# A change to a kernel

A Trainium2 kernel in raw Bass. Each change is traced through the code before it is run; then its result is given, and at the end why.

## The reference

~~~python
import numpy as np
import jax
import jax.numpy as jnp
def _softmax(x, axis=-1):
    return jax.nn.softmax(x, axis=axis)
def _gelu(x):
    return jax.nn.gelu(x, approximate=True)
def _silu(x):
    return jax.nn.silu(x)
def _sigmoid(x):
    return jax.nn.sigmoid(x)
def _layernorm(x, axis=-1, eps=1e-05):
    m = jnp.mean(x, axis=axis, keepdims=True)
    v = jnp.var(x, axis=axis, keepdims=True)
    return (x - m) / jnp.sqrt(v + eps)
def _scatter_add(tgt, idx, src, axis=0):
    return tgt.at[idx].add(src)
def _segment_sum(src, seg, n):
    return jax.ops.segment_sum(src, seg, n)
kernel_name = 'mk_adj_resnorm_d1_adj_r2_442dab'
def setup_inputs(seed: int=0):
    np.random.seed(seed)
    _w = jnp.asarray
    def _rec_inputs():
        import jax
        import jax.numpy as jnp
        _gk = jax.random.key(seed)
        x = -9.806e-05 + 1 * jax.random.normal(jax.random.fold_in(_gk, 1), (4096, 128), jnp.float32)
        _a = jax.random.bernoulli(jax.random.fold_in(_gk, 2), 0.000976562, (4096, 4096))
        _a = jnp.logical_or(_a, jnp.swapaxes(_a, -1, -2))
        _a = jnp.logical_or(_a, jnp.eye(4096, dtype=bool))
        adj = _a.astype(jnp.int32)
        return (x, adj)
    x, adj = _rec_inputs()
    def _L0_gnn_setup():
        import jax, jax.numpy as jnp
        import numpy as np
        NEG_INF = -9000000000000000.0
        LEAKY_SLOPE = 0.2
        key = jax.random.key(seed)
        k1, k2, k3, k4 = jax.random.split(key, 4)
        N, dim = (2048, 128)
        hidden = jax.random.normal(k1, (N, dim), dtype=jnp.float32)
        adj = jax.random.randint(k2, (N, N), 0, 5)
        W = jax.random.normal(k3, (4, dim), dtype=jnp.float32) * (1.0 / np.sqrt(dim))
        b = jax.random.normal(k4, (4,), dtype=jnp.float32) * 0.01
        return {'hidden': hidden, 'adj': adj, 'W': W, 'b': b}
    _L0_gnn_all = _L0_gnn_setup()
    _L0_gnn_in = {k: v for k, v in _L0_gnn_all.items() if k in ('W', 'b')}
    del _L0_gnn_all
    return {'x': x, 'adj': adj, 'L0_gnn_W': _L0_gnn_in['W'], 'L0_gnn_b': _L0_gnn_in['b']}
def reference(x, adj, L0_gnn_W, L0_gnn_b):
    import jax
    import jax.numpy as jnp
    def _L0_gnn_ref(hidden, adj, W, b):
        import jax, jax.numpy as jnp
        import numpy as np
        NEG_INF = -9000000000000000.0
        LEAKY_SLOPE = 0.2
        hw = hidden[None, :, :] * W[:, None, :]
        e = jnp.einsum('knd,md->knm', hw, hidden) + b[:, None, None]
        e = jax.nn.leaky_relu(e, negative_slope=LEAKY_SLOPE)
        neg = jnp.asarray(NEG_INF, dtype=e.dtype)
        alpha = jnp.where(adj == 1, e[0], neg)
        alpha = jnp.where(adj == 2, e[1], alpha)
        alpha = jnp.where(adj == 3, e[2], alpha)
        alpha = jnp.where(adj == 4, e[3], alpha)
        alpha = jax.nn.softmax(alpha, axis=-1)
        return alpha @ hidden
    x = _layernorm(x + _L0_gnn_ref(x, adj, L0_gnn_W, L0_gnn_b), axis=-1)
    return x
_drawn_inputs = setup_inputs
def setup_inputs(seed=0):
    import zlib
    import numpy as np
    out = dict(_drawn_inputs(seed))
    spreads = {}
    factors = {'L0_gnn_b': 50.318}
    for name, (base, spread) in spreads.items():
        noise = np.random.default_rng([zlib.crc32(name.encode()), seed]).standard_normal(out[name].shape)
        drawn = base * np.exp(spread * noise) if base else spread * noise
        out[name] = jnp.asarray(drawn.astype(out[name].dtype))
    for name, factor in factors.items():
        out[name] = (out[name] * factor).astype(out[name].dtype)
    return out
~~~

## The kernel

This version passes the check below. Parts that the changes do not touch are left out, as marked.

~~~python
import concourse.bass as bass
from concourse import mybir
from contextlib import ExitStack
P = 128
BANK = 512
SLOPE = 0.2
EPS = 1e-5
NEG = -9000000000000000.0
BIG = 2.0 ** 63
X_SCALE = 16.0
XW_SCALE = 64.0
PROB_SCALE = 4096.0
SCORE_SCALE = X_SCALE * XW_SCALE
KINK = 1.0 / SLOPE - 1.0
TINY_SUM = 1e-30
FLAG_SCORE = 1e15
FLAG_PART = 32768.0
UNITS = 8
TURNED = 2
UNITS_T = UNITS - TURNED
EXPS = UNITS_T // 2 + TURNED % 2
def graph_attention(nc, x_d, adj_d, w_d, b_d, out_d):
    f32, f16, bf16, i32 = mybir.dt.float32, mybir.dt.float16, mybir.dt.bfloat16, mybir.dt.int32
    ALU, ACT, AX = mybir.AluOpType, mybir.ActivationFunctionType, mybir.AxisListType
    N, D = x_d.shape
    HEADS = w_d.shape[0]
    TILES = N // P
    PAIRS = TILES // 2
    HALF = 2 * BANK
    QUARTERS = N // HALF
    BLOCKS = BANK // P
# ... lines 32 to 36 left out
    with ctx:
        def sb(name, shape, dt):
            return ctx.enter_context(nc.sbuf_tensor(name, shape, dt))
        def ps(name, shape, dt):
            return ctx.enter_context(nc.psum_tensor(name, shape, dt))
        def sem(name):
            return ctx.enter_context(nc.semaphore(name))
# ... lines 44 to 51 left out
        relu = sb("relu", [P, 2, HALF], f32)
        probs = sb("probs", [P, 2, N], f32)
        probT_hi = sb("probT_hi", [P, 4, BANK], f16)
        probT_lo = sb("probT_lo", [P, 4, BANK], f16)
        turn = sb("turn", [P, 2, 2 * TURNED * BANK], f16)
        turned = sb("turned", [P, 2, 2 * TURNED * BLOCKS, P], f16)
        ident = sb("ident", [P, P], f32)
        ident_mask = sb("ident_mask", [P, P], bf16)
# ... lines 60 to 63 left out
        kink_bias = sb("kink_bias", [P, 1], f32)
        chunk_max = sb("chunk_max", [P, 2, QUARTERS], f32)
        row_max = sb("row_max", [P, TILES], f32)
        max_part = sb("max_part", [P, 2], f32)
        max_kink = sb("max_kink", [P, 2], f32)
        shift = sb("shift", [P, 2], f32)
        part_sum = sb("part_sum", [P, 1], f32)
        started = sb("started", [P, 1], f32)
        inv_sum = sb("inv_sum", [P, 2], f32)
        y_hi = sb("y_hi", [P, 2, D], f32)
        y = sb("y", [P, 2, D], f32)
        stats = sb("stats", [P, 2, 6], f32)
        mean_var = sb("mean_var", [P, 2, 2], f32)
        var_eps = sb("var_eps", [P, 2], f32)
        rstd = sb("rstd", [P, 2], f32)
        warm = sb("warm", [P, 1], f32)
        minus_half = sb("minus_half", [P, 1], f32)
        normed = sb("normed", [P, 2, D], f32)
# ... lines 82 to 92 left out
        trans_ps = work_ps[:, 0:3, :]
# ... lines 94 to 115 left out
        masked_ready = sem("masked_ready")
        relu_ready = sem("relu_ready")
        leaky_ready = sem("leaky_ready")
        last_leaky_ready = sem("last_leaky_ready")
        max_part_ready = sem("max_part_ready")
        max_kink_ready = sem("max_kink_ready")
        shift_ready = sem("shift_ready")
        probs_ready = sem("probs_ready")
        turn_exp_ready = sem("turn_exp_ready")
        turned_in = [sem(f"turned_in{s}") for s in range(2)]
        transposed = sem("transposed")
        high_ready = sem("high_ready")
        low_ready = sem("low_ready")
# ... lines 129 to 135 left out
        eps_added = sem("eps_added")
        rstd_ready = sem("rstd_ready")
        norm_ready = sem("norm_ready")
        stored = [sem(f"stored{s}") for s in range(2)]
# ... lines 140 to 161 left out
        block = ctx.enter_context(nc.Block())
        def back(r, lag):
            return (r - lag) // UNITS, (r - lag) % UNITS
        def back_t(j, r, lag):
            for i in range(2):
                off, u = back(r, lag - 2 + i)
                if isinstance(j, int) and 2 * j + off == i:
                    return off, u
            off, u = back(r, lag)
            return (-2 * TILES, u) if first(2 * j + off, 2) else (off, u)
        def back_0(j, r, lag):
            off, u = back(r, lag - 2)
            if isinstance(j, int) and 2 * j + off == 0:
                return off, u
            off, u = back(r, lag)
            return (-2 * TILES, u) if first(2 * j + off) else (off, u)
        def bank(i, g):
            return (UNITS * i + g) % 3
        def wait_bank(eng, i, g):
            if first(i):
                eng.wait_ge(xT_split, 3 if g < 2 else 4)
                eng.wait_ge(xwT_split, 3 if g < 2 else 4)
            if UNITS * i + g >= 3:
                eng.wait_ge(low_ready, UNITS * i + g - 2)
        def probT_slot(i, g):
            return (UNITS_T * i + g - TURNED) % 4
        def wait_probT(eng, i, g):
            k = UNITS_T * i + g - TURNED - 4
            if k >= 0:
                t = k % UNITS_T
                eng.wait_ge(mixed, UNITS * (k // UNITS_T) + t + (2 if t == UNITS_T - 1 else 1))
        def is_last(tile):
            return isinstance(tile, int) and tile == TILES - 1
        def exists(tile):
            return not isinstance(tile, int) or 0 <= tile < TILES
        def first(tile, n=1):
            return isinstance(tile, int) and tile < n
        def over_pairs(eng, pair, peeled, drained=2):
            for j in range(peeled):
                pair(j)
# ... lines 202 to 205 left out
        def written_out(pair, drained=2):
            for j in range(PAIRS + drained):
                pair(j)
        def set_up_ps(c):
            return work_ps[:, 2 * (c % 2):2 * (c % 2) + 2, :].rearrange("p a b -> p (a b)")
        def settled(eng):
            eng.sem_inc(passed, 1)
        WARM_UP = 8
        KEEP_WARM = 4
        HEAD = 1
        HEAD_RELU_LAG = 2
        HEAD_MASKED_LAG = 3
        MASKED_LAG = 2
        RELU_LAG = 3
        EXP_LAG = 10
        LAST_LEAKY_LAG = 11
        T_LAG = 13
        TURN_EXP_LAG = T_LAG - 1
        HI_LAG = T_LAG
        LO_LAG = T_LAG + 1
        MIX_LAG = T_LAG + 2
        NORM_LAG = MIX_LAG + 22
        X_RANGE_AT = (5, 9, 13)
        RANGE_FLAGS_AT = (2, 4, 5, 6)
        FLAGS_AT = (6, 7, 8, 12, 13)
        @block.sync
        def _(sp):
            n = TILES // QUARTERS
            for c in range(QUARTERS):
                sp.dma_start(x[:, n * c:n * c + n, :], x_rows[:, n // 2 * c:n // 2 * c + n // 2, :, :]).then_inc(x_loaded[c], 16)
                if c == 1:
                    sp.dma_start(adj[:, 0, 0:N // 2], adj_rows[0, :, 0, 0:N // 2]).then_inc(adj_begun[0], 16)
            sp.dma_start(adj[:, 0, N // 2:N], adj_rows[0, :, 0, N // 2:N]).then_inc(adj_loaded[0], 16)
            sp.dma_start(adj[:, 1, 0:N // 2], adj_rows[1, :, 0, 0:N // 2]).then_inc(adj_begun[1], 16)
            sp.dma_start(adj[:, 1, N // 2:N], adj_rows[1, :, 0, N // 2:N]).then_inc(adj_loaded[1], 16)
            STORE_LAG = 6
            TURN_LAG = 3
            def pair(j):
                for s in range(2):
                    i = 2 * j + s
                    if exists(i) and not first(i, 2):
                        sp.wait_ge(mask_ready, QUARTERS * i - QUARTERS)
                        sp.dma_start(adj[:, s, :], adj_rows[s, :, bass.ds(j, 1), :]).then_inc(adj_loaded[s], 16)
                    k = i - STORE_LAG
                    if exists(k):
                        store(k, j - 3, s)
                    if exists(i - TURN_LAG):
                        turn_tile(i - TURN_LAG, 1 - s)
            def turn_tile(k, s):
                if not first(k, 2):
                    sp.wait_ge(mixed, UNITS * k - UNITS)
                    settled(sp)
                sp.wait_ge(low_ready, UNITS * k + TURNED)
                settled(sp)
                sp.dma_start_transpose(turned[:, s, :, :], turn[:, s, :]).then_inc(turned_in[s], 16)
            def store(k, a, s):
                sp.wait_ge(norm_ready, k + 1)
                settled(sp)
                sp.dma_start(out_rows[s, :, bass.ds(a, 1), :], normed[:, s, :]).then_inc(stored[s], 16)
            over_pairs(sp, pair, peeled=3, drained=3)
            sp.wait_ge(flag_ready, 1)
            general = sp.value_load(flag_word[0:1, 0:1], min_val=0, max_val=1)
            for s in range(2):
# ... lines 269 to 278 left out
        def _(pool):
# ... lines 280 to 288 left out
            def make_mask(i, s, c):
                cols = slice(HALF * c, HALF * c + HALF)
                if first(i, 2) and c < 2:
                    pool.wait_ge(adj_begun[s], 16)
                elif c == 0 or first(i, 2):
                    pool.wait_ge(adj_loaded[s], 8 * (i - s) + 16)
                if not first(i, 2):
                    pool.wait_ge(masked_ready, QUARTERS * i - 2 * QUARTERS + c + 1)
                settled(pool)
                nc.gpsimd.tensor_scalar(mask[:, s, cols], adj[:, s, cols], -1.0, BIG,
                                        ALU.add, ALU.mult).then_inc(mask_ready, 1)
            def leaky(i, s, c):
                width = HALF if c < QUARTERS - 1 else BANK
                part = probs[:, s, HALF * c:HALF * c + width]
                pool.wait_ge(relu_ready, QUARTERS * i + c + 1)
                nc.gpsimd.tensor_tensor(part, part, relu[:, c % 2, 0:width], ALU.add).then_inc(leaky_ready, 1)
            def deviation(i, s):
                pool.wait_ge(eps_added, i + 1)
                nc.gpsimd.tensor_tensor(rstd[:, s:s + 1], var_eps[:, s:s + 1], minus_half[:, :],
                                        ALU.pow).then_inc(rstd_ready, 1)
            for c in range(QUARTERS):
                make_mask(0, 0, c)
            def pair(j):
                for s in range(2):
                    i = 2 * j + s
                    for c in range(QUARTERS):
                        if exists(i) and not first(i, HEAD):
                            leaky(i, s, c)
                        if c == 1 and exists(i - 3):
                            deviation(i - 3, 1 - s)
                        if exists(i + 1):
                            make_mask(i + 1, 1 - s, c)
            for j in range(3):
                pair(j)
            with pool.Fori(3, PAIRS - 1) as j:
                pair(j)
            for j in range(PAIRS - 1, PAIRS + 1):
                pair(j)
            deviation(TILES - 1, 1)
            pool.wait_ge(flag_ready, 1)
            general = pool.value_load(flag_word[0:1, 0:1], min_val=0, max_val=1)
            with pool.If(general > 0):
                for s in range(2):
                    pool.wait_ge(stored[s], 16 * PAIRS)
                with pool.Fori(0, TILES) as t:
                    pool.wait_ge(g_var, t + 1)
                    settled(pool)
                    nc.gpsimd.tensor_scalar(var_eps[:, 0:1], mean_var[:, 0, 1:2], EPS, None,
# ... lines 337 to 347 left out
        def _(pe):
# ... lines 349 to 413 left out
                    nc.tensor.matmul(out, ident_mask[:, :], mask[:, 0, cols], start=False, stop=True)\
                        .then_inc(scores_ready, 1)
            def transposes(j, r):
                off, g = back_t(j, r, T_LAG)
                i = 2 * j + off
                if not exists(i) or g < TURNED:
                    return
                pe.wait_ge(probs_ready, EXPS * i + g // 2 - TURNED // 2 + 1)
                wait_bank(pe, i, g)
                for k in range(BLOCKS):
                    m = g * BANK + k * P
                    last = nc.tensor.transpose(trans_ps[:, bank(i, g), P * k:P * k + P], probs[:, off % 2, m:m + P],
                                               ident[:, :])
                last.then_inc(transposed, 1)
            def mix(j, r):
                off, g = back_t(j, r, MIX_LAG)
                i = 2 * j + off
                if exists(i) and g >= TURNED:
                    if g == TURNED and not first(i):
                        pe.wait_ge(y_ready, i)
                    mix_unit(i, g)
                    n = g - (UNITS - 3 if is_last(i) else UNITS - 2)
                    if 0 <= n < TURNED:
                        mix_turned(i, off % 2, n)
            def mix_block(m, hi, lo, begin, end):
                nc.tensor.matmul(mixed_ps[:, 0:2 * D + 1], hi, xparts[:, m, 0:2 * D + 1], start=begin,
                                 stop=False, skip_group_check=True)
                return nc.tensor.matmul(mixed_ps[:, D:2 * D + 1], lo, xparts[:, m, D:2 * D + 1], start=False,
                                        stop=end, skip_group_check=True)
# ... lines 443 to 454 left out
            def mix_turned(i, s, g):
                if g == 0:
                    pe.wait_ge(turned_in[s], 8 * (i - s) + 16)
                for k in range(BLOCKS):
                    m = g * BLOCKS + k
                    last = mix_block(m, turned[:, s, m, :], turned[:, s, TURNED * BLOCKS + m, :],
                                     False, not is_last(i) and m == TURNED * BLOCKS - 1)
                last.then_inc(mixed, 1)
            def pair(j):
                for r in range(2 * UNITS):
                    if isinstance(j, int) and j == 2 and r == 0:
                        pe.wait_ge(xwT_split, QUARTERS)
                    scores(j, r)
                    if isinstance(j, int) and j == 0 and r in (1, 3):
                        make_xT(2 + r // 2)
                    transposes(j, r)
                    if isinstance(j, int) and j == PAIRS and r == 10:
                        pe.wait_ge(flag_cleared, 1)
                        pe.wait_ge(flag_local, 1)
                        nc.tensor.transpose(score_ps[:, 0, 0:P], flag_wide[:, :], ident[:, :]).then_inc(flag_turned, 1)
                    mix(j, r)
# ... lines 476 to 511 left out
        def _(act):
# ... lines 513 to 545 left out
            def do_head_relu(j, r):
# ... lines 547 to 557 left out
                nc.scalar.activation(relu[:, c % 2, :], score_ps[:, c % 2, :], ACT.Relu,
                                     bias=relu_bias[:, :], scale=KINK).then_inc(relu_ready, 1)
            def do_relu(j, r):
                off, u = back(r, RELU_LAG)
                i = 2 * j + off
                if u % 2 or first(i, HEAD) or not exists(i):
                    return
                q = QUARTERS * i + u // 2
                c = u // 2
                act.wait_ge(masked_ready, q + 1)
                if c >= 2 or not first(i, HEAD + 1):
                    act.wait_ge(leaky_ready, QUARTERS * (i - HEAD) + c - 1)
                if c == 1 and not first(i, HEAD + 1):
                    act.wait_ge(last_leaky_ready, i - HEAD)
                nc.scalar.activation(relu[:, c % 2, :], probs[:, off % 2, HALF * c:HALF * c + HALF], ACT.Relu,
                                     bias=relu_bias[:, :], scale=KINK).then_inc(relu_ready, 1)
            def do_exp(j, r):
                off, u = back(r, EXP_LAG)
                i = 2 * j + off
                if u % 2 or not exists(i):
                    return
                if first(i):
                    if u == 0:
                        exp_chunk(i, off % 2, 0)
                    if u < UNITS - 2:
                        exp_chunk(i, off % 2, u // 2 + 1)
                else:
                    exp_chunk(i, off % 2, u // 2)
            def wait_leaky(i, c):
                act.wait_ge(shift_ready, i + 1)
                if first(i, HEAD):
                    act.wait_ge(masked_ready, QUARTERS * i + c + 1)
                else:
                    act.wait_ge(leaky_ready, QUARTERS * (i - HEAD) + c + 1)
                    if c == QUARTERS - 1:
                        act.wait_ge(last_leaky_ready, i - HEAD + 1)
            def exp_chunk(i, s, c):
                cols = slice(max(HALF * c, TURNED * BANK), HALF * c + HALF)
                if cols.start >= cols.stop:
                    return
                wait_leaky(i, c)
                part = probs[:, s, cols]
                nc.scalar.activation(part, part, ACT.Exp, bias=shift[:, s:s + 1],
                                     scale=1.0 / SCORE_SCALE).then_inc(probs_ready, 1)
            def do_turn_exp(j, r):
                off, g = back_t(j, r, TURN_EXP_LAG)
                i = 2 * j + off
                if g >= TURNED or not exists(i):
                    return
                s = off % 2
                wait_leaky(i, 0)
                wait_bank(act, i, g)
                nc.scalar.activation(trans_ps[:, bank(i, g), :], probs[:, s, g * BANK:g * BANK + BANK], ACT.Exp,
                                     bias=shift[:, s:s + 1], scale=1.0 / SCORE_SCALE).then_inc(turn_exp_ready, 1)
            def do_high(j, r):
                off, g = back_t(j, r, HI_LAG)
                i = 2 * j + off
                if not exists(i):
                    return
                s = off % 2
                if g < TURNED:
                    act.wait_ge(turn_exp_ready, TURNED * i + g + 1)
                    if not first(i, 2):
                        act.wait_ge(turned_in[s], 8 * (i - s))
                    out = turn[:, s, g * BANK:g * BANK + BANK]
                else:
                    act.wait_ge(transposed, UNITS_T * i + g - TURNED + 1)
                    wait_probT(act, i, g)
                    out = probT_hi[:, probT_slot(i, g), :]
                nc.scalar.activation(out, trans_ps[:, bank(i, g), :], ACT.Copy,
                                     scale=PROB_SCALE).then_inc(high_ready, 1)
            def pair(j):
                for r in range(2 * UNITS):
                    do_head_relu(j, r)
                    do_turn_exp(j, r)
                    do_high(j, r)
                    do_relu(j, r)
                    do_exp(j, r)
                    if isinstance(j, int) and j == 0 and r == 9:
                        xwT_high(2)
                        xwT_high(3)
                    if isinstance(j, int) and j == 0 and r in (3, 5):
                        xT_high(2 + r // 4)
                    if isinstance(j, int) and j == 0 and r == 7:
                        x_high(3)
# ... lines 643 to 661 left out
        def _(dve):
# ... lines 663 to 665 left out
            def split_xT(c):
                cols = slice(HALF * c, HALF * c + HALF)
                dve.wait_ge(xT_hi_ready, c + 1)
                nc.vector.scalar_tensor_tensor(out=xT_lo[:, cols], in0=set_up_ps(c), scalar=X_SCALE,
                                               in1=xT_hi[:, cols], op0=ALU.mult, op1=ALU.subtract)\
                    .then_inc(xT_split, 1)
# ... lines 672 to 678 left out
            def do_x_low(c):
                rows = slice(TILES // QUARTERS * c, TILES // QUARTERS * (c + 1))
                dve.wait_ge(xparts_hi, c + 1)
                nc.vector.scalar_tensor_tensor(out=xparts[:, rows, 0:D], in0=x[:, rows, :], scalar=X_SCALE,
                                               in1=xparts[:, rows, D:2 * D], op0=ALU.mult, op1=ALU.subtract)\
                    .then_inc(xparts_ready, 1)
# ... lines 685 to 699 left out
            nc.vector.tensor_scalar(relu_bias[:, :], b_all[:, 0:1], KINK * SLOPE * SCORE_SCALE, None,
                                    ALU.mult).then_inc(bias_ready, 1)
            do_x_low(1)
            split_xwT(0)
            split_xT(1)
            do_x_low(2)
            split_xwT(1)
            def do_low(j, r):
                off, g = back_t(j, r, LO_LAG)
                i = 2 * j + off
                if not exists(i):
                    return
                dve.wait_ge(high_ready, UNITS * i + g + 1)
                s = off % 2
                if g < TURNED:
                    if not first(i, 2):
                        dve.wait_ge(turned_in[s], 8 * (i - s))
                    hi = turn[:, s, g * BANK:g * BANK + BANK]
                    lo = turn[:, s, (TURNED + g) * BANK:(TURNED + g) * BANK + BANK]
                else:
                    wait_probT(dve, i, g)
                    hi, lo = probT_hi[:, probT_slot(i, g), :], probT_lo[:, probT_slot(i, g), :]
                nc.vector.scalar_tensor_tensor(out=lo, in0=trans_ps[:, bank(i, g), :], scalar=PROB_SCALE,
                                               in1=hi, op0=ALU.mult, op1=ALU.subtract).then_inc(low_ready, 1)
            def max_of(i, s, c):
                return chunk_max[:, s, c:c + 1] if c < QUARTERS - 1 else row_max[:, bass.ds(i, 1)]
# ... lines 726 to 767 left out
                    in1=mask[:, s, HALF * c:HALF * c + HALF],
                    scale=1.0, scalar=chunk_max[:, s, c - 1:c] if c else -3e38, op0=ALU.add, op1=ALU.max,
                    accum_out=max_of(i, s, c)).then_inc(masked_ready, 1)
            def do_last_leaky(j, r):
                off, u = back(r, LAST_LEAKY_LAG)
                i = 2 * j + off
                if u or first(i, HEAD) or not exists(i):
                    return
                dve.wait_ge(relu_ready, QUARTERS * i + QUARTERS)
                part = probs[:, off % 2, N - BANK:N]
                nc.vector.tensor_tensor(part, part, relu[:, 1, BANK:HALF], ALU.add).then_inc(last_leaky_ready, 1)
            def do_max(j, r, step):
                off, u = back(r, MASKED_LAG + (6, 7)[step])
                i = 2 * j + off
                if u or first(i, HEAD) or not exists(i):
                    return
                s = off % 2
                m = row_max[:, bass.ds(i, 1)]
                if step == 0:
                    dve.wait_ge(masked_ready, QUARTERS * i + QUARTERS)
                    if first(i, HEAD + 1):
                        dve.wait_ge(bias_ready, 3)
                    nc.vector.tensor_scalar(max_part[:, s:s + 1], m, -1.0 / SCORE_SCALE, None,
                                            ALU.mult).then_inc(max_part_ready, 1)
                    nc.vector.tensor_scalar(max_kink[:, s:s + 1], m, -KINK / SCORE_SCALE, kink_bias[:, :],
                                            ALU.mult, ALU.add).then_inc(max_kink_ready, 1)
                else:
                    dve.wait_ge(max_part_ready, i - HEAD + 1)
                    dve.wait_ge(max_kink_ready, i - HEAD + 1)
                    nc.vector.tensor_scalar(shift[:, s:s + 1], max_kink[:, s:s + 1], 0.0, max_part[:, s:s + 1],
                                            ALU.min, ALU.add).then_inc(shift_ready, 1)
            def do_tail(j, r, step):
                off, u = back_0(j, r, MIX_LAG + (8, 8, 8, 10, 10, 11)[step])
                i = 2 * j + off
                if u or not exists(i):
                    return
                s = off % 2
                if step == 0:
                    dve.wait_ge(mixed, UNITS * i + UNITS)
                    nc.vector.reciprocal(inv_sum[:, s:s + 1], mixed_ps[:, 2 * D:2 * D + 1]).then_inc(inv_ready, 1)
                elif step == 1:
                    dve.wait_ge(inv_ready, i + 1)
                    nc.vector.scalar_tensor_tensor(out=y_hi[:, s, :], in0=mixed_ps[:, D:2 * D],
                                                   scalar=inv_sum[:, s:s + 1],
                                                   in1=x[:, bass.ds(i, 1), :].rearrange("p a d -> p (a d)"),
                                                   op0=ALU.mult, op1=ALU.add).then_inc(y_hi_ready, 1)
                elif step == 2:
                    dve.wait_ge(y_hi_ready, i + 1)
                    if not first(i, 2):
                        dve.wait_ge(norm_ready, i - 1)
                    nc.vector.scalar_tensor_tensor(out=y[:, s, :], in0=mixed_ps[:, 0:D],
                                                   scalar=inv_sum[:, s:s + 1], in1=y_hi[:, s, :],
                                                   op0=ALU.mult, op1=ALU.add).then_inc(y_ready, 1)
                elif step == 3:
                    dve.wait_ge(y_ready, i + 1)
                    nc.vector.bn_stats(stats[:, s, :], y[:, s, :]).then_inc(stats_ready, 1)
                elif step == 4:
                    dve.wait_ge(stats_ready, i + 1)
                    settled(dve)
                    nc.vector.bn_aggr(mean_var[:, s, :], stats[:, s, :]).then_inc(var_ready, 1)
                else:
                    dve.wait_ge(var_ready, i + 1)
                    nc.vector.tensor_scalar(var_eps[:, s:s + 1], mean_var[:, s, 1:2], EPS, None,
                                            ALU.add).then_inc(eps_added, 1)
            def do_norm(j, r):
                for i, slot in ((TILES - 2, -2), (2 * j + back(r, NORM_LAG)[0], 0)):
                    off, u = back(r, NORM_LAG + slot)
                    if u or 2 * j + off != i or not exists(i) or (slot == 0 and i == TILES - 2):
                        continue
                    s = i % 2
                    dve.wait_ge(rstd_ready, i + 1)
                    if not first(i, 2):
                        dve.wait_ge(stored[s], 8 * (i - s))
                    nc.vector.tensor_scalar(normed[:, s, :], y[:, s, :], mean_var[:, s, 0:1], rstd[:, s:s + 1],
                                            ALU.subtract, ALU.mult).then_inc(norm_ready, 1)
            def do_range_flags(step):
                n = QUARTERS
                if step == 0:
                    nc.vector.tensor_scalar(w_limit[:, 0:1], w_scaled[:, :], 1.0 / FLAG_PART, None,
                                            ALU.mult).then_inc(flag_step, 1)
                    dve.wait_ge(flag_step, n + 1)
                    nc.vector.tensor_scalar(flag_scaled[:, 0:n], flag_parts[:, 0:n], X_SCALE / FLAG_PART, None,
                                            ALU.mult).then_inc(flag_step, 1)
                elif step == 1:
                    dve.wait_ge(flag_step, n + 2)
# ... lines 853 to 883 left out
            def pair(j):
                for r in range(2 * UNITS):
                    do_tail(j, r, 0)
                    do_head_masked(j, r)
                    do_low(j, r)
                    do_tail(j, r, 1)
                    do_tail(j, r, 2)
                    do_tail(j, r, 3)
                    do_norm(j, r)
                    do_masked(j, r)
                    do_tail(j, r, 5)
                    do_max(j, r, 1)
                    do_tail(j, r, 4)
                    do_last_leaky(j, r)
                    if isinstance(j, int) and j == 0 and r in (4, 6):
                        split_xT(r // 2)
                    if isinstance(j, int) and j == 0 and r == 8:
                        do_x_low(3)
                    if isinstance(j, int) and j == 0 and r == 11:
                        split_xwT(3)
                    if isinstance(j, int) and j == 1 and r in X_RANGE_AT:
                        do_range_flag(1 + X_RANGE_AT.index(r))
                    if isinstance(j, int) and j == PAIRS and r in RANGE_FLAGS_AT:
                        do_range_flags(RANGE_FLAGS_AT.index(r))
                    if isinstance(j, int) and j == PAIRS and r in FLAGS_AT:
                        do_flags(FLAGS_AT.index(r))
                    do_max(j, r, 0)
                    do_head_max(j, r)
                    if isinstance(j, int) and j == 0 and r == 9:
                        split_xwT(2)
# ... lines 914 to 916 left out
            with dve.If(general > 0):
                dve.wait_ge(norm_ready, TILES)
                STEPS = HEADS + UNITS * (4 + 3 * HEADS) + 4
                with dve.Fori(0, TILES) as t:
# ... lines 921 to 966 left out
                    STEPS_USED = done
                assert STEPS_USED == HEADS + UNITS * (4 + 3 * HEADS) + 4, STEPS_USED
            dve.nop()
_INS = ["x", "adj", "L0_gnn_W", "L0_gnn_b"]
def kernel(**inputs):
# ... lines 972 to 977 left out
    for name in _INS:
        a = np.ascontiguousarray(inputs[name])
        arrays[f"in_{name}"] = a
        args.append(nc.dram_tensor(f"in_{name}", a.shape, mb.dt.from_np(a.dtype), kind="ExternalInput").ap())
    out = nc.dram_tensor("out", inputs["x"].shape, mb.dt.float32, kind="ExternalOutput").ap()
# ... lines 983 to 985 left out
~~~

## The check

Each version is built for the chip and then run in the instruction-level simulator with its race detector on. The run must end, and the outputs must be finite and agree with the reference within bounds. A version can fail by a data race, a semaphore race, a deadlock, NaN or inf, wrong values, a read of memory that it has not written, or a refusal by the build. The simulator fills memory that was never written with NaN and refuses most reads of bytes that still belong to an earlier tile. The race detector takes semaphore waits and drains, with what follows from them, as order. Queue order serves between TensorE's matmuls and transposes, except in the row-tile case below; on another engine it does not order a compute instruction's write after an earlier compute instruction's read, whatever the distance. It also counts as data races, when nothing orders them, two engines on one PSUM bank and 32-partition quadrant, reads included; two matmuls from different row tiles of one tiling mode into one bank and quadrant; and two Pool instructions in which different Q7 cores both read or both write the same 16 partitions, the cores being counted from each operand's start partition. A wait on an engine's compute instruction covers its earlier compute instructions. Most reads of SBUF or PSUM bytes last written under another tensor's name are refused, padding included.

## Change 1, to the kernel above

~~~diff
--- before.py
+++ after.py
@@ -16,7 +16,8 @@
 FLAG_SCORE = 1e15
 FLAG_PART = 32768.0
 UNITS = 8
-TURNED = 2
+TURNED = 3
+PEAKED = 2
 UNITS_T = UNITS - TURNED
 EXPS = UNITS_T // 2 + TURNED % 2
 def graph_attention(nc, x_d, adj_d, w_d, b_d, out_d):
@@ -53,7 +54,8 @@
         probs = sb("probs", [P, 2, N], f32)
         probT_hi = sb("probT_hi", [P, 4, BANK], f16)
         probT_lo = sb("probT_lo", [P, 4, BANK], f16)
-        turn = sb("turn", [P, 2, 2 * TURNED * BANK], f16)
+        turn = sb("turn", [P, 2 * TURNED * BANK], f16)
+        flat = sb("flat", [P, PEAKED * BANK], f32)
         turned = sb("turned", [P, 2, 2 * TURNED * BLOCKS, P], f16)
         ident = sb("ident", [P, P], f32)
         ident_mask = sb("ident_mask", [P, P], bf16)
@@ -67,6 +69,8 @@
         max_part = sb("max_part", [P, 2], f32)
         max_kink = sb("max_kink", [P, 2], f32)
         shift = sb("shift", [P, 2], f32)
+        steep = sb("steep", [P, 2], f32)
+        neg_mean = sb("neg_mean", [P, 2], f32)
         part_sum = sb("part_sum", [P, 1], f32)
         started = sb("started", [P, 1], f32)
         inv_sum = sb("inv_sum", [P, 2], f32)
@@ -116,12 +120,14 @@
         masked_ready = sem("masked_ready")
         relu_ready = sem("relu_ready")
         leaky_ready = sem("leaky_ready")
-        last_leaky_ready = sem("last_leaky_ready")
         max_part_ready = sem("max_part_ready")
         max_kink_ready = sem("max_kink_ready")
         shift_ready = sem("shift_ready")
         probs_ready = sem("probs_ready")
         turn_exp_ready = sem("turn_exp_ready")
+        steep_ready = sem("steep_ready")
+        flat_ready = sem("flat_ready")
+        larger_ready = sem("larger_ready")
         turned_in = [sem(f"turned_in{s}") for s in range(2)]
         transposed = sem("transposed")
         high_ready = sem("high_ready")
@@ -162,13 +168,6 @@
         block = ctx.enter_context(nc.Block())
         def back(r, lag):
             return (r - lag) // UNITS, (r - lag) % UNITS
-        def back_t(j, r, lag):
-            for i in range(2):
-                off, u = back(r, lag - 2 + i)
-                if isinstance(j, int) and 2 * j + off == i:
-                    return off, u
-            off, u = back(r, lag)
-            return (-2 * TILES, u) if first(2 * j + off, 2) else (off, u)
         def back_0(j, r, lag):
             off, u = back(r, lag - 2)
             if isinstance(j, int) and 2 * j + off == 0:
@@ -190,6 +189,15 @@
             if k >= 0:
                 t = k % UNITS_T
                 eng.wait_ge(mixed, UNITS * (k // UNITS_T) + t + (2 if t == UNITS_T - 1 else 1))
+        def due(j, r, lag, lag_0=None):
+            t = 2 * UNITS * j + r
+            if lag_0 is not None and t == lag_0:
+                return 0
+            i, u = divmod(t - lag, UNITS)
+            return i if u == 0 and 0 <= i < TILES and (lag_0 is None or i > 0) else None
+        def turn_free(eng, i):
+            if not first(i):
+                eng.wait_ge(turned_in[(i - 1) % 2], 16 * ((i - 1) // 2 + 1))
         def is_last(tile):
             return isinstance(tile, int) and tile == TILES - 1
         def exists(tile):
@@ -218,13 +226,13 @@
         MASKED_LAG = 2
         RELU_LAG = 3
         EXP_LAG = 10
-        LAST_LEAKY_LAG = 11
         T_LAG = 13
+        PEAK_EXP_LAG = EXP_LAG + 1
+        LARGER_LAG = PEAK_EXP_LAG + 1
         TURN_EXP_LAG = T_LAG - 1
         HI_LAG = T_LAG
         LO_LAG = T_LAG + 1
         MIX_LAG = T_LAG + 2
-        NORM_LAG = MIX_LAG + 22
         X_RANGE_AT = (5, 9, 13)
         RANGE_FLAGS_AT = (2, 4, 5, 6)
         FLAGS_AT = (6, 7, 8, 12, 13)
@@ -238,7 +246,7 @@
             sp.dma_start(adj[:, 0, N // 2:N], adj_rows[0, :, 0, N // 2:N]).then_inc(adj_loaded[0], 16)
             sp.dma_start(adj[:, 1, 0:N // 2], adj_rows[1, :, 0, 0:N // 2]).then_inc(adj_begun[1], 16)
             sp.dma_start(adj[:, 1, N // 2:N], adj_rows[1, :, 0, N // 2:N]).then_inc(adj_loaded[1], 16)
-            STORE_LAG = 6
+            STORE_LAG = 5
             TURN_LAG = 3
             def pair(j):
                 for s in range(2):
@@ -248,7 +256,7 @@
                         sp.dma_start(adj[:, s, :], adj_rows[s, :, bass.ds(j, 1), :]).then_inc(adj_loaded[s], 16)
                     k = i - STORE_LAG
                     if exists(k):
-                        store(k, j - 3, s)
+                        store(k, j - 3 + s, 1 - s)
                     if exists(i - TURN_LAG):
                         turn_tile(i - TURN_LAG, 1 - s)
             def turn_tile(k, s):
@@ -257,7 +265,7 @@
                     settled(sp)
                 sp.wait_ge(low_ready, UNITS * k + TURNED)
                 settled(sp)
-                sp.dma_start_transpose(turned[:, s, :, :], turn[:, s, :]).then_inc(turned_in[s], 16)
+                sp.dma_start_transpose(turned[:, s, :, :], turn[:, :]).then_inc(turned_in[s], 16)
             def store(k, a, s):
                 sp.wait_ge(norm_ready, k + 1)
                 settled(sp)
@@ -298,26 +306,34 @@
                 nc.gpsimd.tensor_scalar(mask[:, s, cols], adj[:, s, cols], -1.0, BIG,
                                         ALU.add, ALU.mult).then_inc(mask_ready, 1)
             def leaky(i, s, c):
-                width = HALF if c < QUARTERS - 1 else BANK
-                part = probs[:, s, HALF * c:HALF * c + width]
-                pool.wait_ge(relu_ready, QUARTERS * i + c + 1)
-                nc.gpsimd.tensor_tensor(part, part, relu[:, c % 2, 0:width], ALU.add).then_inc(leaky_ready, 1)
+                part = probs[:, s, HALF * c:HALF * c + HALF]
+                pool.wait_ge(relu_ready, QUARTERS * HEAD + (QUARTERS - 1) * (i - HEAD) + c)
+                nc.gpsimd.tensor_tensor(part, part, relu[:, c % 2, :], ALU.add).then_inc(leaky_ready, 1)
             def deviation(i, s):
-                pool.wait_ge(eps_added, i + 1)
+                pool.wait_ge(eps_added, 2 * i + 2)
                 nc.gpsimd.tensor_tensor(rstd[:, s:s + 1], var_eps[:, s:s + 1], minus_half[:, :],
                                         ALU.pow).then_inc(rstd_ready, 1)
+            def normalise(i, s):
+                pool.wait_ge(rstd_ready, i + 1)
+                if not first(i, 2):
+                    pool.wait_ge(stored[s], 8 * (i - s))
+                settled(pool)
+                nc.gpsimd.tensor_scalar(normed[:, s, :], y[:, s, :], neg_mean[:, s:s + 1], rstd[:, s:s + 1],
+                                        ALU.add, ALU.mult).then_inc(norm_ready, 1)
             for c in range(QUARTERS):
                 make_mask(0, 0, c)
             def pair(j):
                 for s in range(2):
                     i = 2 * j + s
                     for c in range(QUARTERS):
-                        if exists(i) and not first(i, HEAD):
+                        if exists(i) and not first(i, HEAD) and c > 0:
                             leaky(i, s, c)
                         if c == 1 and exists(i - 3):
                             deviation(i - 3, 1 - s)
                         if exists(i + 1):
                             make_mask(i + 1, 1 - s, c)
+                        if c == 1 and exists(i - 3):
+                            normalise(i - 3, 1 - s)
             for j in range(3):
                 pair(j)
             with pool.Fori(3, PAIRS - 1) as j:
@@ -325,6 +341,7 @@
             for j in range(PAIRS - 1, PAIRS + 1):
                 pair(j)
             deviation(TILES - 1, 1)
+            normalise(TILES - 1, 1)
             pool.wait_ge(flag_ready, 1)
             general = pool.value_load(flag_word[0:1, 0:1], min_val=0, max_val=1)
             with pool.If(general > 0):
@@ -414,7 +431,7 @@
                     nc.tensor.matmul(out, ident_mask[:, :], mask[:, 0, cols], start=False, stop=True)\
                         .then_inc(scores_ready, 1)
             def transposes(j, r):
-                off, g = back_t(j, r, T_LAG)
+                off, g = back_0(j, r, T_LAG)
                 i = 2 * j + off
                 if not exists(i) or g < TURNED:
                     return
@@ -426,15 +443,19 @@
                                                ident[:, :])
                 last.then_inc(transposed, 1)
             def mix(j, r):
-                off, g = back_t(j, r, MIX_LAG)
+                off, g = back_0(j, r, MIX_LAG)
                 i = 2 * j + off
                 if exists(i) and g >= TURNED:
                     if g == TURNED and not first(i):
                         pe.wait_ge(y_ready, i)
                     mix_unit(i, g)
-                    n = g - (UNITS - 3 if is_last(i) else UNITS - 2)
+                    n = g - (UNITS - 1 - TURNED if is_last(i) else UNITS - 2)
                     if 0 <= n < TURNED:
                         mix_turned(i, off % 2, n)
+                off, g = back_0(j, r, MIX_LAG + UNITS)
+                i = 2 * j + off
+                if g == 0 and exists(i) and not is_last(i):
+                    mix_turned(i, off % 2, TURNED - 1)
             def mix_block(m, hi, lo, begin, end):
                 nc.tensor.matmul(mixed_ps[:, 0:2 * D + 1], hi, xparts[:, m, 0:2 * D + 1], start=begin,
                                  stop=False, skip_group_check=True)
@@ -560,15 +581,13 @@
             def do_relu(j, r):
                 off, u = back(r, RELU_LAG)
                 i = 2 * j + off
-                if u % 2 or first(i, HEAD) or not exists(i):
+                if u % 2 or u == 0 or first(i, HEAD) or not exists(i):
                     return
                 q = QUARTERS * i + u // 2
                 c = u // 2
                 act.wait_ge(masked_ready, q + 1)
-                if c >= 2 or not first(i, HEAD + 1):
-                    act.wait_ge(leaky_ready, QUARTERS * (i - HEAD) + c - 1)
-                if c == 1 and not first(i, HEAD + 1):
-                    act.wait_ge(last_leaky_ready, i - HEAD)
+                if c == QUARTERS - 1 or not first(i, HEAD + 1):
+                    act.wait_ge(leaky_ready, (QUARTERS - 1) * (i - HEAD) + (0, -1, 1)[c - 1])
                 nc.scalar.activation(relu[:, c % 2, :], probs[:, off % 2, HALF * c:HALF * c + HALF], ACT.Relu,
                                      bias=relu_bias[:, :], scale=KINK).then_inc(relu_ready, 1)
             def do_exp(j, r):
@@ -577,10 +596,10 @@
                 if u % 2 or not exists(i):
                     return
                 if first(i):
-                    if u == 0:
-                        exp_chunk(i, off % 2, 0)
                     if u < UNITS - 2:
                         exp_chunk(i, off % 2, u // 2 + 1)
+                elif u == 0:
+                    exp_flat(i, off % 2)
                 else:
                     exp_chunk(i, off % 2, u // 2)
             def wait_leaky(i, c):
@@ -588,38 +607,48 @@
                 if first(i, HEAD):
                     act.wait_ge(masked_ready, QUARTERS * i + c + 1)
                 else:
-                    act.wait_ge(leaky_ready, QUARTERS * (i - HEAD) + c + 1)
-                    if c == QUARTERS - 1:
-                        act.wait_ge(last_leaky_ready, i - HEAD + 1)
+                    act.wait_ge(leaky_ready, (QUARTERS - 1) * (i - HEAD) + c)
             def exp_chunk(i, s, c):
                 cols = slice(max(HALF * c, TURNED * BANK), HALF * c + HALF)
-                if cols.start >= cols.stop:
-                    return
                 wait_leaky(i, c)
                 part = probs[:, s, cols]
                 nc.scalar.activation(part, part, ACT.Exp, bias=shift[:, s:s + 1],
                                      scale=1.0 / SCORE_SCALE).then_inc(probs_ready, 1)
+            def exp_flat(i, s):
+                act.wait_ge(shift_ready, i + 1)
+                if not first(i, HEAD + 1):
+                    act.wait_ge(larger_ready, PEAKED * (i - HEAD))
+                nc.scalar.activation(flat[:, :], probs[:, s, 0:PEAKED * BANK], ACT.Exp, bias=shift[:, s:s + 1],
+                                     scale=1.0 / SCORE_SCALE).then_inc(flat_ready, 1)
             def do_turn_exp(j, r):
-                off, g = back_t(j, r, TURN_EXP_LAG)
-                i = 2 * j + off
-                if g >= TURNED or not exists(i):
-                    return
-                s = off % 2
-                wait_leaky(i, 0)
+                for g in range(TURNED):
+                    lag = PEAK_EXP_LAG if g < PEAKED else TURN_EXP_LAG
+                    i = due(j, r, lag + g, TURN_EXP_LAG - 2 + g)
+                    if i is not None:
+                        exp_unit(i, i % 2, g)
+            def exp_unit(i, s, g):
                 wait_bank(act, i, g)
-                nc.scalar.activation(trans_ps[:, bank(i, g), :], probs[:, s, g * BANK:g * BANK + BANK], ACT.Exp,
-                                     bias=shift[:, s:s + 1], scale=1.0 / SCORE_SCALE).then_inc(turn_exp_ready, 1)
+                part = probs[:, s, g * BANK:g * BANK + BANK]
+                if g < PEAKED and not first(i, HEAD):
+                    act.wait_ge(steep_ready, i - HEAD + 1)
+                    bias, scale = steep[:, s:s + 1], (1.0 + KINK) / SCORE_SCALE
+                else:
+                    wait_leaky(i, g * BANK // HALF)
+                    bias, scale = shift[:, s:s + 1], 1.0 / SCORE_SCALE
+                nc.scalar.activation(trans_ps[:, bank(i, g), :], part, ACT.Exp, bias=bias,
+                                     scale=scale).then_inc(turn_exp_ready, 1)
             def do_high(j, r):
-                off, g = back_t(j, r, HI_LAG)
+                off, g = back_0(j, r, HI_LAG)
                 i = 2 * j + off
                 if not exists(i):
                     return
-                s = off % 2
                 if g < TURNED:
-                    act.wait_ge(turn_exp_ready, TURNED * i + g + 1)
-                    if not first(i, 2):
-                        act.wait_ge(turned_in[s], 8 * (i - s))
-                    out = turn[:, s, g * BANK:g * BANK + BANK]
+                    if g < PEAKED and not first(i, HEAD):
+                        act.wait_ge(larger_ready, PEAKED * (i - HEAD) + g + 1)
+                    else:
+                        act.wait_ge(turn_exp_ready, TURNED * i + g + 1)
+                    turn_free(act, i)
+                    out = turn[:, g * BANK:g * BANK + BANK]
                 else:
                     act.wait_ge(transposed, UNITS_T * i + g - TURNED + 1)
                     wait_probT(act, i, g)
@@ -629,8 +658,8 @@
             def pair(j):
                 for r in range(2 * UNITS):
                     do_head_relu(j, r)
+                    do_high(j, r)
                     do_turn_exp(j, r)
-                    do_high(j, r)
                     do_relu(j, r)
                     do_exp(j, r)
                     if isinstance(j, int) and j == 0 and r == 9:
@@ -705,17 +734,15 @@
             do_x_low(2)
             split_xwT(1)
             def do_low(j, r):
-                off, g = back_t(j, r, LO_LAG)
+                off, g = back_0(j, r, LO_LAG)
                 i = 2 * j + off
                 if not exists(i):
                     return
                 dve.wait_ge(high_ready, UNITS * i + g + 1)
-                s = off % 2
                 if g < TURNED:
-                    if not first(i, 2):
-                        dve.wait_ge(turned_in[s], 8 * (i - s))
-                    hi = turn[:, s, g * BANK:g * BANK + BANK]
-                    lo = turn[:, s, (TURNED + g) * BANK:(TURNED + g) * BANK + BANK]
+                    turn_free(dve, i)
+                    hi = turn[:, g * BANK:g * BANK + BANK]
+                    lo = turn[:, (TURNED + g) * BANK:(TURNED + g) * BANK + BANK]
                 else:
                     wait_probT(dve, i, g)
                     hi, lo = probT_hi[:, probT_slot(i, g), :], probT_lo[:, probT_slot(i, g), :]
@@ -768,16 +795,16 @@
                     in1=mask[:, s, HALF * c:HALF * c + HALF],
                     scale=1.0, scalar=chunk_max[:, s, c - 1:c] if c else -3e38, op0=ALU.add, op1=ALU.max,
                     accum_out=max_of(i, s, c)).then_inc(masked_ready, 1)
-            def do_last_leaky(j, r):
-                off, u = back(r, LAST_LEAKY_LAG)
-                i = 2 * j + off
-                if u or first(i, HEAD) or not exists(i):
-                    return
-                dve.wait_ge(relu_ready, QUARTERS * i + QUARTERS)
-                part = probs[:, off % 2, N - BANK:N]
-                nc.vector.tensor_tensor(part, part, relu[:, 1, BANK:HALF], ALU.add).then_inc(last_leaky_ready, 1)
+            def do_larger(j, r, g):
+                i = due(j, r, LARGER_LAG + g)
+                if i is None or first(i, HEAD):
+                    return
+                dve.wait_ge(flat_ready, i - HEAD + 1)
+                dve.wait_ge(turn_exp_ready, TURNED * i + g + 1)
+                out = trans_ps[:, bank(i, g), :]
+                nc.vector.tensor_tensor(out, out, flat[:, g * BANK:g * BANK + BANK], ALU.max).then_inc(larger_ready, 1)
             def do_max(j, r, step):
-                off, u = back(r, MASKED_LAG + (6, 7)[step])
+                off, u = back(r, MASKED_LAG + (6, 7, 7)[step])
                 i = 2 * j + off
                 if u or first(i, HEAD) or not exists(i):
                     return
@@ -791,13 +818,17 @@
                                             ALU.mult).then_inc(max_part_ready, 1)
                     nc.vector.tensor_scalar(max_kink[:, s:s + 1], m, -KINK / SCORE_SCALE, kink_bias[:, :],
                                             ALU.mult, ALU.add).then_inc(max_kink_ready, 1)
+                elif step == 2:
+                    dve.wait_ge(shift_ready, i + 1)
+                    nc.vector.tensor_scalar(steep[:, s:s + 1], shift[:, s:s + 1], kink_bias[:, :], None,
+                                            ALU.subtract).then_inc(steep_ready, 1)
                 else:
                     dve.wait_ge(max_part_ready, i - HEAD + 1)
                     dve.wait_ge(max_kink_ready, i - HEAD + 1)
                     nc.vector.tensor_scalar(shift[:, s:s + 1], max_kink[:, s:s + 1], 0.0, max_part[:, s:s + 1],
                                             ALU.min, ALU.add).then_inc(shift_ready, 1)
             def do_tail(j, r, step):
-                off, u = back_0(j, r, MIX_LAG + (8, 8, 8, 10, 10, 11)[step])
+                off, u = back_0(j, r, MIX_LAG + (10, 10, 10, 12, 12, 13)[step])
                 i = 2 * j + off
                 if u or not exists(i):
                     return
@@ -827,19 +858,10 @@
                     nc.vector.bn_aggr(mean_var[:, s, :], stats[:, s, :]).then_inc(var_ready, 1)
                 else:
                     dve.wait_ge(var_ready, i + 1)
+                    nc.vector.tensor_scalar(neg_mean[:, s:s + 1], mean_var[:, s, 0:1], -1.0, None,
+                                            ALU.mult).then_inc(eps_added, 1)
                     nc.vector.tensor_scalar(var_eps[:, s:s + 1], mean_var[:, s, 1:2], EPS, None,
                                             ALU.add).then_inc(eps_added, 1)
-            def do_norm(j, r):
-                for i, slot in ((TILES - 2, -2), (2 * j + back(r, NORM_LAG)[0], 0)):
-                    off, u = back(r, NORM_LAG + slot)
-                    if u or 2 * j + off != i or not exists(i) or (slot == 0 and i == TILES - 2):
-                        continue
-                    s = i % 2
-                    dve.wait_ge(rstd_ready, i + 1)
-                    if not first(i, 2):
-                        dve.wait_ge(stored[s], 8 * (i - s))
-                    nc.vector.tensor_scalar(normed[:, s, :], y[:, s, :], mean_var[:, s, 0:1], rstd[:, s:s + 1],
-                                            ALU.subtract, ALU.mult).then_inc(norm_ready, 1)
             def do_range_flags(step):
                 n = QUARTERS
                 if step == 0:
@@ -885,16 +907,17 @@
                 for r in range(2 * UNITS):
                     do_tail(j, r, 0)
                     do_head_masked(j, r)
+                    do_tail(j, r, 5)
+                    do_larger(j, r, 0)
                     do_low(j, r)
                     do_tail(j, r, 1)
                     do_tail(j, r, 2)
                     do_tail(j, r, 3)
-                    do_norm(j, r)
                     do_masked(j, r)
-                    do_tail(j, r, 5)
                     do_max(j, r, 1)
                     do_tail(j, r, 4)
-                    do_last_leaky(j, r)
+                    do_max(j, r, 2)
+                    do_larger(j, r, 1)
                     if isinstance(j, int) and j == 0 and r in (4, 6):
                         split_xT(r // 2)
                     if isinstance(j, int) and j == 0 and r == 8:
~~~

### Trace

1. The diff, in order.
 - Constants: TURNED 3, PEAKED 2, so UNITS_T=5 and EXPS=5//2+1=3.
 - Buffers: `turn` loses its slot axis, `flat` is new, `turned` grows to 24 blocks per slot, `steep` and `neg_mean` are new.
 - Semaphores: `last_leaky_ready` goes; `steep_ready`, `flat_ready` and `larger_ready` come.
 - Schedule: `back_t` goes, `due` and `turn_free` come, and lags change.
 - SP: the store is one slot earlier and the transpose reads the single `turn`.
 - Pool: `leaky` only for c>0; `normalise` is new.
 - PE: `back_0` is used, and the third turned group moves to MIX_LAG+UNITS.
 - ACT: relu counts, `exp_flat`, `exp_unit`, `do_high` placed before `do_turn_exp`.
 - DVE: `do_larger`, max step 2, later tail lags, `neg_mean`; `do_norm` and `do_last_leaky` removed.

2. Space. `turn` goes from 8192 to 6144 B, `flat` adds 4096, `turned` goes from 8192 to 12288: about 6 KiB more. Some declarations are left out, so no total can be formed. The visible large tensors give no sign of reaching the limit.

3. Symbolic indices. `turned_in[(i - 1) % 2]` and `divmod(t - lag, UNITS)` need integer tiles on ACT and DVE. Their `pair` drivers are left out. The old DVE `do_norm` already compared `2 * j + off != i` and indexed with `i % 2`, and `written_out` exists. Nothing printed contradicts written-out loops. Pool's Fori runs j=3..14: `normalise(i-3, 1-s)` uses `i + 1`, `8*(i-s)` and a static slot, which is fine.

4. Arithmetic of the first 1024 columns. Is an untreated score enough? Leaky is s + max(0, 4s+0.8b), which equals max(s, 5s+0.8b) in unscaled terms. `exp_flat` gives exp(s+shift). `exp_unit` uses scale (1+KINK)/SCORE_SCALE and bias `shift - kink_bias`. The shift formula min(0, -4m+kink_bias)-m makes kink_bias = -0.8b, so steep is shift+0.8b. Exp is monotone, so the maximum is the leaky exp. Both exponents are at most about 0, so nothing overflows; masked entries near -9e18 give 0.

5. Relu and leaky counts. Tile 0 makes four relus and later tiles three, so leaky(i,c) waits 4+3(i-1)+c; tile 1, c=1 gives 5, correct. Relu slots are c%2. Relu(i,1) follows leaky(i-1,3), count 3(i-1); relu(i,2) follows leaky(i-1,2), 3(i-1)-1; relu(i,3) follows leaky(i,1), 3(i-1)+1. The tuple `(0, -1, 1)` matches. Tile 1 with c=1,2 skips that wait, but `masked_ready` for tile 1 covers DVE's earlier reads of the head relu slots.

6. Exp counts. Tile 0 makes chunks 1,2,3 at u=0,2,4; others at u=2,4,6, so three each. Transposes wait 3i+g//2-1+1: g=3 gives 1, g=4,5 give 2, g=6,7 give 3. Chunk 1 starts at column 1536, and unit 2 (1024..1535) is exponentiated into PSUM after `wait_leaky(i,1)`. No unit is missed.

7. Mixed counts. An ordinary tile issues g3,g4,g5,g6,T0,g7,T1, then T2 eight slots after its g=0. Unit t=4 (g7) is number 6 = t+2, and t=0..3 are t+1, as `wait_probT` says. The last tile runs g3,g4,T0,g5,T1,g6,T2,g7; `wait_probT` only ever waits for its t=0. Tile 0's T2 falls at time 21, tile 1's at 31; `back_0` gives no duplicate. T2 of i at 8i+23 precedes the next tile's start at 8i+26. The stop is on m=11=TURNED*BLOCKS-1. `mix_unit` is left out.

8. PSUM banks. Exp(i,0) at 8i+11 waits low_ready 8i-2, unit (i-1,5), which DVE does at 8i+11 from ACT's high at 8i+10. Exp(i,1) at 8i+12 needs low (i-1,6) at 8i+12, whose high ACT issued at 8i+11 ahead of the exp, thanks to the swapped order. Larger(i,0) at 8i+12 waits exp(i,0) and flat; high(i,0) at 8i+13 waits larger 2(i-1)+1; low follows high. Every ACT/DVE hand-over on the bank has a semaphore. `tensor_tensor` in `do_larger` reads one PSUM and one SBUF tensor in fp32 and writes fp32, within the rule in the Trainium skill's PSUM page of at most one PSUM tensor input for VectorE.

9. Tile 0 set-up. Exp(0,0) at 10 needs xwT_split 3, done by DVE at 9; exp(0,2) at 12 needs 4, done at 11. Low(0,0) comes at 12. No cycle.

10. `flat` reuse. exp_flat(i) at 8i+10 waits larger 2(i-1), tile i-1's second, at DVE 8i+5. Closed. `steep[s]` is rewritten at 8i+9 after DVE has already waited for high(i-2,1) and beyond, which covers ACT's read. `shift[s]`, last read by exp_chunk(i-2,3) at ACT 8i, is covered by the wait for high(i-2,4), issued after it.

11. Single `turn`. High(i,0) waits turned_in[(i-1)%2] ≥ 16((i-1)//2+1): for i=1 it is sem0≥16, for i=2 sem1≥16, for i=31 sem0≥256. SP transposes after low_ready 8k+3, which includes high through DVE's wait. `turned[s]` is rewritten after mixed ≥ 8k-8, and that count includes T2 of tile k-2. All transposes come from one stream and use full counts of 16.

12. Can SP stall it? Slot k+3 holds load(k+3), store(k-2), turn(k). Store needs normalise(k-2), on Pool after leaky(k+1,1) (relu at 8k+13) and tail step 5 at 8k+12. The first consumers, high(k+1,0) and T0(k), are both at 8k+21. The loads need only masks already made by Pool. For the last tile, T0(31) at 267 needs normalise(29), whose tail is at 260. No cycle.

13. Store indices. s=0 gives k=2j-5, a=j-3, slot 1; s=1 gives k=2j-4, a=j-2, slot 0. Tile 31 is stored at i=36, j=18, inside PAIRS+3.

14. Normalise hazards. It waits rstd_ready, which followed eps_added 2i+2, so `neg_mean`, `var_eps` and y are complete. `normed[s]` waits stored 8(i-s). Is Pool's overwrite of `rstd[s]` ordered after its own earlier read? Deviation(i) waits eps_added, and DVE tail step 2 of tile i waited norm_ready ≥ i-1, so it is. The same wait protects `y`, `neg_mean`, `var_eps` and `mean_var`. Operands all start at partition 0, so core ownership agrees.

15. `probs` overwrite. `do_masked`'s waits are left out. At its time 8i+2+2c, DVE has run low(i-2,2c+1), whose high_ready wait already covers exp_flat, the exp units and, through `transposed`, PE's reads. The new reads are ordered even by printed waits.

16. Tail. PE's tile i start at 8i+18 waits y_ready i, made at DVE 8i+17; reciprocal waits mixed 8i+8 and T2 is at 8i+23 against 8i+25. Tile 31 ends at 276, below 288.

17. Weighing. No fault was found. The riskiest new access is the overwrite of the single `turn` by ACT and DVE, closed by `eng.wait_ge(turned_in[(i - 1) % 2], 16 * ((i - 1) // 2 + 1))`. What remains is the unseen drivers, `mix_unit` and `do_masked`. The forecast is a pass.

Verdict before the run: it passes the check (chance of passing: 84 in 100).

### Result

The version passed the check. It also gave the right result on a Trainium2 chip.

## Why change 1 passed

A near version failed with a data race:

~~~text
RaceCondition: Single-core race (core 0)
WRITE(relu) without proper synchronization with prior op READ(relu) which is Pool instruction #25, but this WRITE is only synchronized with Pool instructions through #23.
Prior Instruction I-295 :  PL TensorTensor wait:S[relu_ready]>=7 out=[dt.float32@probs_set+7168:[[8192, 128], [1, 1024]]] in=[dt.float32@probs_set+7168:[[8192, 128], [1, 1024]], dt.float32@relu_set+1024:[[2048, 128], [1, 1024]]] op=AluOpType.add  update:S[leaky_ready]++1
[cut]
~~~

From that version to this one:

~~~diff
--- before.py
+++ after.py
@@ -588,5 +588,5 @@
                 act.wait_ge(masked_ready, q + 1)
                 if c == QUARTERS - 1 or not first(i, HEAD + 1):
-                    act.wait_ge(leaky_ready, (QUARTERS - 1) * (i - HEAD) + c - 2)
+                    act.wait_ge(leaky_ready, (QUARTERS - 1) * (i - HEAD) + (0, -1, 1)[c - 1])
                 nc.scalar.activation(relu[:, c % 2, :], probs[:, off % 2, HALF * c:HALF * c + HALF], ACT.Relu,
                                      bias=relu_bias[:, :], scale=KINK).then_inc(relu_ready, 1)
~~~

The easiest place to break is reuse of the two `relu` slots, because tiles after tile 0 now use only c=1, 2, 3. `relu[:, c % 2, :]` therefore runs 1, 0, 1 within a tile and starts again at slot 1. `relu(i,1)` must follow the third leaky of tile i-1, count 3(i-1). `relu(i,2)` follows the second, 3(i-1)-1, and `relu(i,3)` follows `leaky(i,1)`, 3(i-1)+1. The tuple `(0, -1, 1)[c - 1]` gives exactly these.

The near version's `c - 2` gives -1, 0, 1, so c=1 waits one leaky too few. Its message shows this. The Pool read waits `relu_ready` >= 7, which is tile 1, c=3, at `relu_set+1024` (slot 1). The writer is not named in the printed part, but the counts identify it. The next write to slot 1 after that read is `relu(2,1)`, which waits `leaky_ready` >= 2 where 3 is needed. The second leaky is Pool's #23, and one mask instruction stands between it and #25. The rule, from the check and the message, is that a write on another engine needs a semaphore wait covering the earlier read.

Before the change, four relus per tile alternated slots evenly, and `leaky_ready` with `last_leaky_ready` covered them. The single `turn` is held by `turn_free` on both writers. `turn_free` without its wait was not run.

The trace in hindsight. The forecast was right. Step 5 decided it: it worked out, for each c, which leaky last read the slot, and matched the tuple 0, -1, 1. The near version's value is one too low at c=1, one higher than needed at c=2, and the same at c=3. Steps 8, 11 and 14 closed the bank hand-overs, the single `turn` and the reuse of `rstd`. One reason in step 8 was false: it credits the swapped order of `do_high` and `do_turn_exp` for high (i-1,6) coming before exp(i,1), but these fall in different slots, 8i+11 and 8i+12, so either order gives that. Its conclusion stands. Step 5's cover for tile 1, c=1 and 2 rested on the left-out `do_head_masked`, step 15 partly on `do_masked`, step 7 on `mix_unit`, step 3 on the unseen drivers, and step 4 inferred `kink_bias` from the shift formula. The pass settles those doubts and the space doubt of step 2 for the build and simulator; the separate chip run gave the right result.

To carry over. When a change drops one item from a loop that alternates two buffer slots and makes the count per tile odd, recompute for every position which earlier reader last held that slot and compare its semaphore count with the wait, because one linear formula may no longer fit.
